# A change to a kernel

A Trainium2 kernel in Tile for eight cores. Each change is traced through the code before it is run; then its result is given, and at the end why.

## The inputs

From the reference program:

~~~python
kernel_name = 'mk_seq_postln_d1_jaxref_r4_957358'
~~~

The reference program's inputs, by name, type and shape, before any split over the cores:

~~~text
L0_attn_x: bfloat16 [16, 512, 256]
L0_attn_wq: bfloat16 [256, 256]
L0_attn_bq: bfloat16 [256]
L0_attn_wk: bfloat16 [256, 256]
L0_attn_bk: bfloat16 [256]
L0_attn_wv: bfloat16 [256, 256]
L0_attn_bv: bfloat16 [256]
L0_attn_wp: bfloat16 [256, 256]
L0_attn_bp: bfloat16 [256]
L0_ffn_gate_w: bfloat16 [32, 256]
L0_ffn_gate_up_w: bfloat16 [32, 256, 256]
L0_ffn_down_w: bfloat16 [32, 256, 128]
~~~

## The kernel

This version passes the check below.

~~~python
import numpy as np
import ml_dtypes
import concourse.bass as bass
from concourse import mybir
from concourse.kernels.custom_comms.mesh import tile_mesh_allgather_device
F32 = mybir.dt.float32
BF = mybir.dt.bfloat16
ACTF = mybir.ActivationFunctionType
ALU = mybir.AluOpType
AX = mybir.AxisListType
EPS = 1e-5
KAPPA = 0.02 * 16.0
C0 = 13.0
CAP = 64
NC = CAP // 16
Y_BUFS = 2
WARM = True
FR = 63.0 / 128.0
MAGIC = 12582912.0
F16 = mybir.dt.float16
U16 = mybir.dt.uint16
def input_shard_spec():
    return {"L0_attn_x": (("core_a", "core_b", "hbm"), None, None)}
def _tables():
    half = np.arange(8, dtype=np.float64)
    alpha = 1.0 / 10000.0 ** (2.0 * half / 16)
    ang = np.arange(512, dtype=np.float64)[None, :] * alpha[:, None]
    c, s = np.cos(ang), np.sin(ang)
    blk = np.concatenate([c, c, -s, s], 0)
    trig = np.tile(blk, (4, 1)).astype(np.float32)
    expand = np.zeros((128, 256), np.float32)
    for o in range(128):
        h, d = divmod(o, 16)
        base = (h // 4) * 128 + 32 * (h % 4)
        expand[o, base + d] = 1
        expand[o, base + 16 + (d + 8) % 16] = 1
    dq = np.zeros((128, 128), np.float32)
    dk = np.zeros((128, 128), np.float32)
    aq = np.zeros((128, 128), np.float32)
    for i in range(4):
        for d in range(16):
            for r in (d, 16 + d):
                dq[32 * i + r, 32 * i + d] = 0.25
                dk[32 * i + r, 32 * i + d] = 1
        aq[32 * i:32 * i + 32, 32 * i + 16] = -KAPPA / 16.0
    ident = np.eye(128, dtype=np.float32)
    tri = (np.arange(128)[:, None] <= np.arange(128)[None, :]).astype(np.float32)
    tristrict = (np.arange(128)[:, None] < np.arange(128)[None, :]).astype(np.float32)
    ones = np.ones((128, 128), np.float32)
    cb = np.concatenate([ident, tri, expand, dq, dk, aq, tristrict, ones], 1).astype(ml_dtypes.bfloat16)
    krow = np.zeros((128, 1), np.float32)
    krow[16::32] = 1
    p = np.arange(128)
    eoff = np.tile(np.tile(np.arange(32) * CAP + 1, 2)[None, :], (128, 1))
    mask16 = (p[:, None] // 16 == np.arange(8)[None, :])
    rsel = (p[:, None] % 16 == p[None, :] % 16)
    cf = np.concatenate([trig, krow, np.full((128, 4), -0.5), eoff, mask16, rsel], 1).astype(np.float32)
    ia = np.broadcast_to(np.arange(16)[None, :, None], (128, 16, 64)).reshape(128, -1)
    ib = np.broadcast_to(np.arange(NC)[None, :, None] - 64, (128, NC, 64)).reshape(128, -1)
    tk = np.broadcast_to(p[:, None, None] + 128 * np.arange(2)[None, :, None], (128, 2, 32)).reshape(128, -1)
    ch = np.concatenate([ia, ib, tk, rsel], 1).astype(np.float16)
    return cb, cf, ch
def kernel(tc, ins, outs):
    nc = tc.nc
    x, out = ins["L0_attn_x"], outs[0]
    cb_np, cf_np, ch_np = _tables()
    cb_d = nc.inline_tensor(cb_np, name="cb")
    cf_d = nc.inline_tensor(cf_np, name="cf")
    ch_d = nc.inline_tensor(ch_np, name="ch")
    from contextlib import ExitStack
    with ExitStack() as st:
        cp = st.enter_context(tc.tile_pool(name="cp", bufs=1))
        wk_ = st.enter_context(tc.tile_pool(name="wk", bufs=2))
        pp = st.enter_context(tc.tile_pool(name="pp", bufs=3))
        ps_s = st.enter_context(tc.tile_pool(name="ps_s", bufs=2, space=bass.MemoryType.PSUM))
        ps_m = st.enter_context(tc.tile_pool(name="ps_m", bufs=3, space=bass.MemoryType.PSUM))
        ps_y = st.enter_context(tc.tile_pool(name="ps_y", bufs=1, space=bass.MemoryType.PSUM))
        ps_a = st.enter_context(tc.tile_pool(name="ps_a", bufs=2, space=bass.MemoryType.PSUM))
        warm = cp.tile([128, 512], BF, name="warm")
        nc.vector.memset(warm[:], 0.0)
        wact = cp.tile([128, 8], BF, name="wact")
        nc.scalar.activation(wact[:], warm[:, 0:8], ACTF.Exp)
        for i in range(14):
            ps = ps_m.tile([128, 512], F32, name="mm")
            nc.tensor.matmul(ps[:], warm[:, 0:128], warm[:], start=True, stop=True)
        xT = []
        for b in range(2):
            xT.append(cp.tile([128, 2, 512], BF, name="xT%d" % b))
            if b == 0:
                nc.sync.dma_start_transpose(xT[b][:], x[b])
        cb = cp.tile([128, cb_np.shape[1]], BF, name="cbt")
        nc.scalar.dma_start(cb[:], cb_d[:, :])
        wn = {}
        for n in ("wq", "wk"):
            wn[n] = cp.tile([128, 2, 256], BF, name=n + "n")
            nc.scalar.dma_start(wn[n][:], ins["L0_attn_" + n][:, :].rearrange("(m p) c -> p m c", p=128))
        bcol = cp.tile([128, 3, 2], BF, name="bcol")
        for i, n in enumerate(("bq", "bk", "bv")):
            nc.gpsimd.dma_start(bcol[:, i, :], ins["L0_attn_" + n][:].rearrange("(m p) -> p m", p=128))
        cf = cp.tile([128, cf_np.shape[1]], F32, name="cft")
        nc.scalar.dma_start(cf[:], cf_d[:, :])
        wT = {}
        for n in ("wv", "wp"):
            wT[n] = cp.tile([128, 2, 256], BF, name=n + "T")
            nc.sync.dma_start_transpose(wT[n][:], ins["L0_attn_" + n][:, :])
        nc.sync.dma_start_transpose(xT[1][:], x[1])
        gT = cp.tile([128, 2, 32], BF, name="gT")
        nc.sync.dma_start_transpose(gT[:], ins["L0_ffn_gate_w"][:, :])
        res = cp.tile([128, 8, 256], BF, name="res")
        X = res
        for b in range(2):
            nc.scalar.dma_start(X[:, 4 * b:4 * b + 4, :], x[b].rearrange("(t p) c -> p t c", p=128))
        bpr = cp.tile([128, 256], BF, name="bpr")
        nc.gpsimd.dma_start(bpr[:], ins["L0_attn_bp"][:].unsqueeze(0).to_broadcast([128, 256]))
        ch = cp.tile([128, ch_np.shape[1]], F16, name="cht")
        nc.scalar.dma_start(ch[:], ch_d[:, :])
        guT = cp.tile([128, 2, 8192], BF, name="guT")
        dT = cp.tile([128, 1, 8192], BF, name="dT")
        for i in range(4):
            nc.sync.dma_start_transpose(guT[:, :, i * 2048:(i + 1) * 2048], ins["L0_ffn_gate_up_w"][8 * i:8 * i + 8].rearrange("e r c -> (e r) c"))
            nc.sync.dma_start_transpose(dT[:, :, i * 2048:(i + 1) * 2048], ins["L0_ffn_down_w"][8 * i:8 * i + 8].rearrange("e r c -> (e r) c"))
        o = [0]
        def cut(t, n):
            o[0] += n
            return t[:, o[0] - n:o[0]]
        ident, tri, expand, dq, dk, aq, tris, ones = [cut(cb, n) for n in (128, 128, 256, 128, 128, 128, 128, 128)]
        o[0] = 0
        trig, krow, mhalf, eoff, mask16, rsel = [cut(cf, n) for n in (512, 1, 4, 64, 8, 128)]
        o[0] = 0
        ia, ib, tk, rep16 = [cut(ch, n) for n in (1024, NC * 64, 64, 128)]
        wext = {}
        for n in ("wq", "wk"):
            wext[n] = cp.tile([128, 2, 512], BF, name=n + "x")
            for kc in range(2):
                ps = ps_m.tile([128, 512], F32, name="mm")
                for m in range(2):
                    nc.tensor.matmul(ps[:, m * 256:(m + 1) * 256], wn[n][:, m, kc * 128:(kc + 1) * 128], expand, start=True, stop=True)
                if kc == 0:
                    nc.vector.tensor_copy(wext[n][:, kc, :], ps[:])
                else:
                    nc.scalar.copy(wext[n][:, kc, :], ps[:])
        bext = cp.tile([128, 2, 4], F32, name="bext")
        for i in range(2):
            ps = ps_m.tile([128, 4], F32, name="mm")
            for g in range(4):
                nc.tensor.matmul(ps[:, g:g + 1], expand[:, (g % 2) * 128:(g % 2) * 128 + 128], bcol[:, i, g // 2:g // 2 + 1], start=True, stop=True)
            nc.vector.tensor_copy(bext[:, i, :], ps[:])
        def make_xr():
            bps = ps_m.tile([128, 256], F32, name="mm")
            for kc in range(2):
                nc.tensor.matmul(bps[:], bcol[:, 2, kc:kc + 1].to_broadcast([128, 128]), wT["wp"][:, kc, :], start=kc == 0, stop=kc == 1)
            brow = wk_.tile([128, 256], F32, name="brow", bufs=1)
            nc.vector.tensor_tensor(brow[:], bps[:], bpr[:], ALU.add)
            nc.vector.tensor_copy(BR[0:1, :], brow[0:1, :])
            bhi = wk_.tile([128, 256], BF, name="bhi", bufs=1)
            nc.vector.tensor_copy(bhi[:], brow[:])
            nc.vector.tensor_tensor(BR[32:33, :], brow[32:33, :], bhi[32:33, :], ALU.subtract)
        RL = cp.tile([128, 8, 16], F32, name="RL")
        OV = cp.tile([128, 4], F32, name="OV")
        res2 = cp.tile([128, 528], BF, name="res2")
        BR = cp.tile([128, 256], BF, name="BR")
        nc.gpsimd.memset(BR[:], 0.0)
        z = cp.tile([128, 8, 256], BF, name="z")
        zT = [xT[b][:].rearrange("p k s -> p (k s)").rearrange("p (s k) -> p s k", k=2) for b in range(2)]
        idx1 = [cp.tile([128, 8, 34], U16, name="idx1%d" % b) for b in range(4)]
        idx2 = [cp.tile([128, 2, 66], U16, name="idx2%d" % b) for b in range(4)]
        for b in range(4):
            nc.gpsimd.memset(idx1[b][:], 0)
            nc.gpsimd.memset(idx2[b][:], 0)
        def ln_stats(src):
            mv = wk_.tile([128, 2], F32, name="mv")
            bs = wk_.tile([128, 6], F32, name="bs")
            nc.vector.bn_stats(bs[:], src)
            nc.vector.bn_aggr(mv[:], bs[:])
            ve = wk_.tile([128, 1], F32, name="ve")
            nc.vector.tensor_scalar(ve[:], mv[:, 1:2], EPS, None, ALU.add)
            rs = wk_.tile([128, 1], F32, name="rs")
            nc.gpsimd.tensor_tensor(rs[:], ve[:], mhalf[:, 0:1], ALU.pow)
            return mv, rs
        def ln_apply(dst, src, mv, rs):
            nb = wk_.tile([128, 1], F32, name="nb")
            nc.vector.scalar_tensor_tensor(nb[:], mv[:, 0:1], -1.0, rs[:], ALU.mult, ALU.mult)
            nc.scalar.activation(dst, src, ACTF.Identity, scale=rs[:], bias=nb[:])
        rots, vas, prepped = {}, {}, set()
        def prep(b, safe=False):
            rot = {}
            va = wk_.tile([128, 4, 16, 17], BF, name="va")
            nc.gpsimd.memset(va[:, :, :, 16:17], 1.0)
            rots[b], vas[b] = rot, va
            for i, n in enumerate(("wq", "wk")):
                rot[n] = wk_.tile([128, 4, 512], BF, name="rot" + n)
            items = [(g, i) for g in range(4) for i in range(2)]
            qts = {}
            def proj(n_):
                g, i = items[n_]
                n = ("wq", "wk")[i]
                ps = ps_m.tile([128, 512], F32, name="mm")
                for kc in range(2):
                    nc.tensor.matmul(ps[:], wext[n][:, kc, g * 128:(g + 1) * 128], xT[b][:, kc, :], start=kc == 0, stop=kc == 1)
                qts[n_] = ps
            def mix(n_):
                g, i = items[n_]
                ps = qts[n_]
                qt = wk_.tile([128, 512], BF, name="qt", bufs=3)
                nc.vector.scalar_tensor_tensor(qt[:], ps[:], bext[:, i, g:g + 1], trig, ALU.add, ALU.mult)
                sq = None
                if i == 0 and not safe:
                    sq = wk_.tile([128, 512], BF, name="sq")
                    (nc.vector if b == 0 else nc.gpsimd).tensor_tensor(sq[:], qt[:], qt[:], ALU.mult)
                qts[n_] = (qt, sq)
            def rotate(n_):
                g, i = items[n_]
                qt, sq = qts[n_]
                ps2 = ps_m.tile([128, 512], F32, name="mm")
                if i == 0:
                    nc.tensor.matmul(ps2[:], dq, qt[:], start=True, stop=safe)
                    if not safe:
                        nc.tensor.matmul(ps2[:], aq, sq[:], start=False, stop=True)
                else:
                    nc.tensor.matmul(ps2[:], dk, qt[:], start=True, stop=True)
                qts[n_] = ps2
            def evac(n_):
                g, i = items[n_]
                ps2 = qts.pop(n_)
                if i == 0:
                    nc.scalar.copy(rot["wq"][:, g, :], ps2[:])
                else:
                    nc.scalar.activation(rot["wk"][:, g, :], ps2[:], ACTF.Identity, bias=krow)
            def vproj(t):
                ps = ps_a.tile([128, 256], F32, name="acc")
                for kc in range(2):
                    nc.tensor.matmul(ps[:], xT[b][:, kc, t * 128:(t + 1) * 128], wT["wv"][:, kc, :], start=kc == 0, stop=kc == 1)
                vps[t] = ps
            def vevac(t):
                nc.scalar.copy(va[:, t, :, 0:16], vps.pop(t)[:].rearrange("p (h d) -> p h d", d=16))
            vps = {}
            for n_ in range(11):
                if 0 <= n_ - 3:
                    evac(n_ - 3)
                if 0 <= n_ - 1 < 8:
                    mix(n_ - 1)
                if n_ < 8:
                    proj(n_)
                if 0 <= n_ - 2 < 8:
                    rotate(n_ - 2)
                if n_ % 2 == 1 and n_ < 8:
                    vproj(n_ // 2)
                elif n_ % 2 == 0 and 0 < n_ <= 8:
                    vevac(n_ // 2 - 1)
                yield
            prepped.add(b)
        ready = set()
        started, attended = set(), set()
        def attention(b, safe=False):
            rot, va = rots[b], vas[b]
            units = []
            for q in range(4):
                per = {0: 8, 1: 4, 2: 2, 3: 2}[q]
                for g0 in range(0, 4, per // 2):
                    for r0 in (0, 2):
                        hs = [4 * (g0 + g) + r0 + r for r in range(2) for g in range(per // 2)]
                        units.append((q, hs, g0 == 0 and r0 == 0, g0 + per // 2 == 4 and r0 == 2))
            yps_of = {}
            pend = []
            def scores(u):
                q, hs, _, _ = u
                per = len(hs)
                nk = q + 1
                stride = 1024 // per
                half = per // 2
                sps = [ps_s.tile([128, 512], F32, name="s") for d in range(2)]
                for d in range(2):
                    for k in range(half):
                        h = hs[d * half + k]
                        r = 32 * (h % 4)
                        for kb in range(nk):
                            o = k * stride + kb * 128
                            nc.tensor.matmul(sps[d][:, o:o + 128], rot["wk"][r:r + 32, h // 4, kb * 128:(kb + 1) * 128], rot["wq"][r:r + 32, h // 4, q * 128:(q + 1) * 128], start=True, stop=True)
                P = pp.tile([128, per, nk * 128], BF, name="P")
                for d in range(2):
                    nc.scalar.activation(P[:, d * half:(d + 1) * half, :], sps[d][:].rearrange("p (j c) -> p j c", j=half)[:, :, 0:nk * 128], ACTF.Exp, bias=-C0)
                return P
            def mask(u, P):
                q, per = u[0], len(u[1])
                nc.vector.tensor_tensor(P[:, :, q * 128:(q + 1) * 128], P[:, :, q * 128:(q + 1) * 128], tri.unsqueeze(1).to_broadcast([128, per, 128]), ALU.mult)
            def pv(u, P):
                q, hs, first, last = u
                nk = q + 1
                if first:
                    yps_of[q] = ps_y.tile([128, 16, 17], F32, name="yps")
                yps = yps_of[q]
                for j, h in enumerate(hs):
                    for kb in range(nk):
                        nc.tensor.matmul(yps[:, h, :], P[:, j, kb * 128:(kb + 1) * 128], va[:, kb, h, :], start=first and j == 0 and kb == 0, stop=kb == nk - 1, skip_group_check=True)
                if last:
                    tails.append([lambda: finish(q, yps), lambda: tail0(q), lambda: tail0b(q), lambda: tail1(q), lambda: tail1b(q), lambda: tail2(q), lambda: tail3(q), lambda: tail3b(q)])
            def finish(q, yps):
                rl = RL[:, 4 * b + q, :].unsqueeze(2)
                nc.vector.reciprocal(rl, yps[:, :, 16:17])
                ysb = wk_.tile([128, 16, 16], BF, name="ysb")
                nc.vector.tensor_tensor(ysb[:], yps[:, :, 0:16], rl.to_broadcast([128, 16, 16]), ALU.mult)
                hold[q] = ysb
            tails = []
            hold = {}
            def tail0(q):
                ysb = hold[q]
                yTp = ps_a.tile([128, 2, 128], BF, name="acc")
                for kc in range(2):
                    nc.tensor.transpose(yTp[:, kc, :], ysb[:, kc * 8:(kc + 1) * 8, :].rearrange("p h d -> p (h d)"), ident)
                hold[q] = yTp
            def tail0b(q):
                yTp = hold[q]
                yT = wk_.tile([128, 2, 128], BF, name="yT")
                nc.scalar.copy(yT[:], yTp[:])
                hold[q] = yT
            def tail1(q):
                yT = hold[q]
                pr = ps_a.tile([128, 256], F32, name="acc")
                nc.tensor.matmul(pr[:], ident, X[:, 4 * b + q, :], start=True, stop=False)
                nc.tensor.matmul(pr[:], ones, BR[:], start=False, stop=False)
                for kc in range(2):
                    nc.tensor.matmul(pr[:], yT[:, kc, :], wT["wp"][:, kc, :], start=False, stop=kc == 1)
                hold[q] = pr
            def tail1b(q):
                pr = hold[q]
                hold[q] = (pr,) + ln_stats(pr[:])
            def tail2(q):
                pr, mv, rs = hold[q]
                ln_apply(z[:, 4 * b + q, :], pr[:], mv, rs)
            def tail3(q):
                ps = ps_a.tile([128, 2, 128], BF, name="acc")
                for kc in range(2):
                    nc.tensor.transpose(ps[:, kc, :], z[:, 4 * b + q, kc * 128:(kc + 1) * 128], ident)
                hold[q] = ps
            def tail3b(q):
                ps = hold[q]
                nc.scalar.copy(zT[b][:, q * 128:(q + 1) * 128, :].rearrange("p t k -> p k t"), ps[:])
                ready.add(4 * b + q)
            def run_tail():
                run_tail_once()
                if not eactive:
                    run_tail_once()
            def run_tail_once():
                for tl in tails[:2]:
                    tl.pop(0)()
                if tails and not tails[0]:
                    tails.pop(0)
            if safe:
                for q in range(4):
                    yps = ps_y.tile([128, 16, 17], F32, name="yps")
                    nk = q + 1
                    for h in range(16):
                        r, g = 32 * (h % 4), h // 4
                        sp = ps_s.tile([128, 512], F32, name="s")
                        nc.tensor.matmul(sp[:, 0:nk * 128], rot["wq"][r:r + 32, g, q * 128:(q + 1) * 128], rot["wk"][r:r + 32, g, 0:nk * 128], start=True, stop=True)
                        nc.vector.scalar_tensor_tensor(sp[:, q * 128:nk * 128], tris, -1e30, sp[:, q * 128:nk * 128], ALU.mult, ALU.add)
                        nm = wk_.tile([128, 1], F32, name="nm")
                        nc.vector.reduce_max(nm[:], sp[:, 0:nk * 128], AX.X)
                        nc.vector.tensor_scalar(nm[:], nm[:], -1.0, None, ALU.mult)
                        P = pp.tile([128, 512], BF, name="P")
                        nc.scalar.activation(P[:, 0:nk * 128], sp[:, 0:nk * 128], ACTF.Exp, bias=nm[:])
                        pt = ps_m.tile([128, 512], BF, name="mm")
                        for kb in range(nk):
                            nc.tensor.transpose(pt[:, kb * 128:(kb + 1) * 128], P[:, kb * 128:(kb + 1) * 128], ident)
                        PT = pp.tile([128, 512], BF, name="P")
                        nc.vector.tensor_copy(PT[:, 0:nk * 128], pt[:, 0:nk * 128])
                        for kb in range(nk):
                            nc.tensor.matmul(yps[:, h, :], PT[:, kb * 128:(kb + 1) * 128], va[:, kb, h, :], start=h == 0 and kb == 0, stop=kb == nk - 1, skip_group_check=True)
                    finish(q, yps)
                    for f in (tail0, tail0b, tail1, tail1b, tail2, tail3, tail3b):
                        f(q)
                return
            pend = []
            for u in units + [None, None]:
                if pend:
                    mask(*pend[-1]) if u is not None or len(pend) == 2 else None
                if u is not None:
                    started.add(4 * b + u[0] - 1)
                    P = scores(u)
                if len(pend) == 2 or u is None:
                    pv(*pend.pop(0))
                if u is not None:
                    pend.append((u, P))
                run_tail()
                yield
            attended.add(b)
            while tails:
                run_tail()
                yield
        state = {}
        def route(u):
            b, par = u // 2, u % 2
            st_ = state[u] = {}
            zu = zT[b][:, par * 256:(par + 1) * 256, :]
            lg = ps_a.tile([128, 2, 32], F32, name="acc")
            for t in range(2):
                for kc in range(2):
                    nc.tensor.matmul(lg[:, t, :], zu[:, t * 128:(t + 1) * 128, kc], gT[:, kc, :], start=kc == 0, stop=kc == 1)
            yield
            lgs = wk_.tile([128, 2, 32], F32, name="lgs")
            nc.scalar.copy(lgs[:], lg[:])
            yield
            t8 = wk_.tile([128, 2, 8], F32, name="t8")
            sel = wk_.tile([128, 2, 32], F32, name="sel")
            M = wk_.tile([128, 2, 32], BF, name="M")
            for t in range(2):
                nc.vector.max(t8[:, t, :], lgs[:, t, :])
            for t in range(2):
                nc.vector.match_replace(sel[:, t, :], t8[:, t, :], lgs[:, t, :], -3e38)
            nc.vector.tensor_tensor(M[:], sel[:], lgs[:], ALU.not_equal)
            ls = wk_.tile([128, 2, 32], F32, name="ls")
            nc.vector.tensor_tensor(ls[:], lgs[:], t8[:, :, 0:1].to_broadcast([128, 2, 32]), ALU.subtract)
            yield
            posp = ps_a.tile([128, 64], F32, name="acc")
            nc.tensor.matmul(posp[:], tris, M[:].rearrange("p t e -> p (t e)"), start=True, stop=True)
            ex = wk_.tile([128, 2, 32], F32, name="ex")
            nc.scalar.activation(ex[:], ls[:], ACTF.Exp)
            yield
            pos = wk_.tile([128, 64], F32, name="pos")
            nc.scalar.copy(pos[:], posp[:])
            wm = wk_.tile([128, 2, 32], F32, name="wm")
            nc.vector.tensor_tensor(wm[:], ex[:], M[:], ALU.mult)
            sm = wk_.tile([128, 2], F32, name="sm")
            nc.vector.reduce_sum(sm[:], wm[:], AX.X)
            nc.vector.reciprocal(sm[:], sm[:])
            nc.vector.tensor_tensor(wm[:], wm[:], sm[:].unsqueeze(2).to_broadcast([128, 2, 32]), ALU.mult)
            yield
            c = wk_.tile([128, 64], F32, name="c")
            Mf = M[:].rearrange("p t e -> p (t e)")
            nc.vector.tensor_scalar(c[:], pos[:], 1.0 / 16, -7.5 / 16, ALU.mult, ALU.add)
            nc.vector.tensor_scalar(c[:], c[:], MAGIC, MAGIC, ALU.add, ALU.subtract)
            rm = wk_.tile([128, 64], F16, name="rm")
            nc.vector.scalar_tensor_tensor(rm[:], c[:], -16.0, pos[:], ALU.mult, ALU.add)
            cm = wk_.tile([128, 64], F16, name="cm")
            nc.vector.scalar_tensor_tensor(cm[:], Mf, -64.0, c[:], ALU.mult, ALU.add)
            junk = wk_.tile([128, 64], F32, name="junk")
            nc.vector.scalar_tensor_tensor(junk[:], pos[:], CAP - 0.5, Mf, ALU.is_gt, ALU.mult, accum_out=OV[:, u:u + 1])
            A = wk_.tile([128, 16, 64], F16, name="A")
            nc.vector.tensor_tensor(A[:], ia.rearrange("p (r e) -> p r e", r=16), rm[:].unsqueeze(1).to_broadcast([128, 16, 64]), ALU.is_equal)
            B = wk_.tile([128, NC, 64], F16, name="B")
            nc.vector.tensor_tensor(B[:], ib.rearrange("p (r e) -> p r e", r=NC), cm[:].unsqueeze(1).to_broadcast([128, NC, 64]), ALU.is_equal)
            nc.vector.tensor_tensor(B[:], B[:], tk.unsqueeze(1).to_broadcast([128, NC, 64]), ALU.mult)
            yield
            ip = ps_a.tile([16, 32, 2, NC], F32, name="acc")
            for e in range(32):
                for t in range(2):
                    nc.tensor.matmul(ip[:, e, t, :], A[:, :, t * 32 + e], B[:, :, t * 32 + e], start=e == 0 and t == 0, stop=True, skip_group_check=True)
                if e in (10, 21):
                    yield
            key = wk_.tile([128, 2, 32], F32, name="key")
            keyf = key[:].rearrange("p t e -> p (t e)")
            nc.vector.tensor_tensor(keyf, pos[:], eoff, ALU.add)
            nc.vector.scalar_tensor_tensor(key[:], wm[:], FR, key[:], ALU.mult, ALU.add)
            nc.vector.tensor_tensor(key[:], key[:], M[:], ALU.mult)
            yield
            i16 = wk_.tile([16, 64 * NC], F16, name="i16")
            nc.scalar.copy(i16[:], ip[:].rearrange("p e t c -> p (e t c)"))
            k8 = wk_.tile([128, 2, 8], F32, name="k8")
            for t in range(2):
                nc.vector.max(k8[:, t, :], key[:, t, :])
            s8 = wk_.tile([128, 2, 8], F32, name="s8")
            nc.vector.tensor_scalar(s8[:], k8[:], MAGIC, MAGIC + 1, ALU.add, ALU.subtract)
            w8 = wk_.tile([128, 2, 8], F32, name="w8")
            nc.vector.scalar_tensor_tensor(w8[:], k8[:], -1.0, s8[:], ALU.add, ALU.subtract)
            wb = wk_.tile([128, 2, 8], BF, name="wb", bufs=4)
            nc.vector.tensor_scalar(wb[:], w8[:], 0.5 / FR, None, ALU.mult)
            D = wk_.tile([128, 16, 8], F32, name="D")
            nc.vector.tensor_tensor(D[:], s8[:].rearrange("p t j -> p (t j)").unsqueeze(2).to_broadcast([128, 16, 8]), mask16.unsqueeze(1).to_broadcast([128, 16, 8]), ALU.mult)
            yield
            ipr = ps_a.tile([128, 64 * NC], F32, name="acc")
            nc.tensor.matmul(ipr[:], rep16[0:16, :], i16[:], start=True, stop=True)
            ip2 = ps_a.tile([128, 128], F32, name="acc")
            nc.tensor.matmul(ip2[:], rsel, D[:].rearrange("p a c -> p (a c)"), start=True, stop=True)
            yield
            nc.vector.tensor_copy(idx1[u][:, :, 0:32], ipr[:].rearrange("p (i c) -> p i c", c=32))
            nc.vector.tensor_copy(idx2[u][:, :, 0:64], ip2[:].rearrange("p (t c) -> p t c", t=2))
            st_["w8"] = wb
            routed.add(u)
            yield
        def new_y():
            return wk_.tile([128, 128 * CAP + 128], BF, name="y", bufs=Y_BUFS)
        routed, done, combined, eactive = set(), set(), set(), set()
        def stream_e():
            xgs, ys = {}, {}
            def gather(u, i):
                if (u, i) in xgs:
                    return
                b, par = u // 2, u % 2
                zu = zT[b][:, par * 256:(par + 1) * 256, :]
                xg = xgs[u, i] = wk_.tile([128, 516, 2], BF, name="xg", bufs=8)
                nc.gpsimd.indirect_copy(xg[:].rearrange("p s k -> p (s k)").bitcast(F32), zu.rearrange("p s k -> p (s k)").bitcast(F32), idx1[u][:, i, 0:33], i_know_this_is_slow=True)
            def gu(u, t, i):
                xi = xgs[u, i]
                gp = ps_m.tile([128, 2, 4, 64], F32, name="mm")
                if WARM:
                    nc.tensor.matmul(gp[:].rearrange("p m v s -> p (m v s)"), ident, guT[:, 0, 0:512], start=True, stop=True)
                for m in range(2):
                    for v in range(4):
                        e = 4 * i + v
                        s0 = v * 128 + t * 64
                        for kc in range(2):
                            nc.tensor.matmul(gp[:, m, v, :], guT[:, kc, e * 256 + m * 128:e * 256 + (m + 1) * 128], xi[:, s0:s0 + 64, kc], start=kc == 0, stop=kc == 1)
                th = wk_.tile([128, 4, 64], BF, name="th")
                nc.scalar.activation(th[:], gp[:, 0, :, :], ACTF.Tanh, scale=0.5)
                return gp, th
            def glu(gp, th):
                a1 = wk_.tile([128, 4, 64], BF, name="a1")
                nc.vector.scalar_tensor_tensor(a1[:], th[:], 1.0, gp[:, 0, :, :], ALU.add, ALU.mult)
                h = wk_.tile([128, 4, 64], BF, name="h", bufs=3)
                nc.vector.tensor_tensor(h[:], a1[:], gp[:, 1, :, :], ALU.mult)
                return h
            def down(u, t, i, h):
                op = ps_m.tile([128, 2, 4 * CAP], F32, name="mm")
                for m in range(2):
                    for v in range(4):
                        e = 4 * i + v
                        nc.tensor.matmul(op[:, m, v * CAP:(v + 1) * CAP], dT[:, 0, e * 256 + m * 128:e * 256 + (m + 1) * 128], h[:, v, :], start=True, stop=True)
                return op
            def store(u, t, i, op):
                dst = ys[u][:, t, 4 * i * CAP:(4 * i + 4) * CAP, :].rearrange("p s m -> p m s")
                nc.scalar.copy(dst, op[:])
            items = [(u, t, i) for u in range(4) for t in range(2) for i in range(8)]
            n = 0
            q1 = q2 = q3 = None
            while n < len(items) or q1 or q2 or q3:
                nq2 = (q1[0], glu(*q1[1])) if q1 else None
                if q3:
                    store(*q3[0], q3[1])
                    if q3[0][2] == 7:
                        done.add(q3[0][:2])
                q1 = None
                if n < len(items) and items[n][0] in routed and (items[n][0] < 2 or (items[n][0] - 2, 1) in combined):
                    u, t, i = items[n]
                    if t == 0 and i == 0:
                        yt = new_y()[:, 0:128 * CAP].rearrange("p (t s k) -> p t s k", t=2, k=2)
                        ys[u] = state[u]["y"] = yt
                    if t == 0:
                        for k in range(i, min(i + 4, 8)):
                            gather(u, k)
                    q1 = ((u, t, i), gu(u, t, i))
                    if t == 1 and u + 1 in routed and i >= 1:
                        gather(u + 1, i - 1)
                    n += 1
                    eactive.add(1)
                q3 = (q2[0], down(*q2[0], q2[1])) if q2 else None
                q2 = nq2
                yield
        def combine(u, t):
            y, w8 = state[u]["y"], state[u]["w8"]
            pace = 0 if (u, t) == (3, 1) else 3
            yg = wk_.tile([128, 2, 516, 2], BF, name="yg")
            for i in range(2):
                nc.gpsimd.indirect_copy(yg[:, i].rearrange("p s k -> p (s k)").bitcast(F32), y[:, t].rearrange("p s k -> p (s k)").bitcast(F32), idx2[u][:, t, 32 * i:32 * i + 33], i_know_this_is_slow=True)
                yield
            combined.add((u, t))
            for _ in range(pace):
                yield
            yw = wk_.tile([128, 1024, 2], BF, name="yw", bufs=1)
            po = None
            for i in range(2):
                wp_ = ps_a.tile([128, 512], F32, name="acc")
                for j in range(4):
                    nc.tensor.matmul(wp_[:, j * 128:(j + 1) * 128], w8[:, t, 4 * i + j:4 * i + j + 1].to_broadcast([128, 128]), ident, start=True, stop=True)
                yield
                nc.vector.tensor_tensor(yw[:, 512 * i:512 * i + 512, :], yg[:, i, 0:512, :], wp_[:].unsqueeze(2).to_broadcast([128, 512, 2]), ALU.mult)
            yield
            po = ps_a.tile([128, 2, 128], F32, name="acc")
            pof = po[:].rearrange("p k c -> p (k c)")
            nc.tensor.matmul(pof, ident, z[:, 2 * u + t, :], start=True, stop=False, skip_group_check=True)
            for kc in range(2):
                for j in range(8):
                    nc.tensor.matmul(po[:, kc, :], yw[:, j * 128:(j + 1) * 128, kc], ident, start=False, stop=j == 7, skip_group_check=True)
            yield
            mv, rs = ln_stats(pof)
            yield
            ln_apply(res2[:, t * 256:(t + 1) * 256] if u == 2 else res[:, 2 * u + t, :], pof, mv, rs)
            yield
        every = [nc.dram_tensor("every%d" % b, [8, 128, 1024], BF) for b in range(2)]
        mine = [nc.dram_tensor("mine%d" % b, [128, 1024], BF) for b in range(2)]
        groups = [list(range(8))]
        def send(b):
            nc.sync.dma_start(mine[b][:, :], res[:, 4 * b:4 * b + 4, :].rearrange("p t c -> p (t c)"))
            tile_mesh_allgather_device(tc, every[b][:, :, :], mine[b][:, :], replica_groups=groups)
            for r in range(8):
                eng = nc.sync if r % 2 == 0 else nc.scalar
                eng.dma_start(out[2 * r + b].rearrange("(t p) c -> p t c", p=128), every[b][r].rearrange("p (t c) -> p t c", c=256))
        land = {}
        def send_unit(u):
            if u == 2:
                land["t"] = new_y()
            n = 528 if u == 2 else 512
            o_ = 0 if u == 2 else 8 * 528
            dst = land["t"][:, o_:o_ + 8 * n].rearrange("p (r f) -> p r f", r=8)
            src = res2[:] if u == 2 else res[:, 6:8, :].rearrange("p t c -> p (t c)")
            tile_mesh_allgather_device(tc, dst, src, "R P F -> S P R F", replica_groups=groups)
            ov = out.rearrange("(r b) (s t p) c -> b s p r t c", b=2, s=2, p=128)[1, u % 2]
            for t in range(2):
                for i in range(2):
                    eng = nc.sync if i == 0 else nc.scalar
                    eng.dma_start(ov[:, 4 * i:4 * i + 4, t, :], dst[:, 4 * i:4 * i + 4, t * 256:(t + 1) * 256])
            return dst
        def local_flag():
            ok = wk_.tile([128, 128], F32, name="ok", bufs=1)
            rlf = RL[:].rearrange("p t h -> p (t h)")
            cnt = wk_.tile([128, 3], F32, name="cnt", bufs=1)
            nc.vector.tensor_scalar(ok[:], rlf, 1e30, None, ALU.is_lt)
            nc.vector.scalar_tensor_tensor(ok[:], rlf, 1e-30, ok[:], ALU.is_gt, ALU.mult, accum_out=cnt[:, 0:1])
            nc.vector.reduce_sum(cnt[:, 1:2], OV[:], AX.X)
            nc.vector.tensor_tensor(cnt[:, 2:3], cnt[:, 1:2], cnt[:, 0:1], ALU.subtract)
            nc.vector.tensor_scalar(res2[:, 512:528], cnt[:, 2:3].to_broadcast([128, 16]), -127.5, None, ALU.is_gt)
        def global_flag(dst):
            fs = wk_.tile([128, 8, 1], F32, name="fs", bufs=1)
            nc.vector.tensor_copy(fs[:], dst[:, :, 512:513])
            f1 = wk_.tile([128, 1], BF, name="f1", bufs=1)
            nc.vector.reduce_max(f1[:], fs[:].rearrange("p r o -> p (r o)"), AX.X)
            fp = ps_a.tile([128, 1], F32, name="acc")
            nc.tensor.matmul(fp[:], ones, f1[:], start=True, stop=True)
            fi = wk_.tile([128, 1], mybir.dt.int32, name="fi", bufs=1)
            nc.vector.tensor_scalar(fi[:], fp[:], 0.5, None, ALU.is_gt)
            return fi
        def safe_moe(b):
            cps = ps_m.tile([32, 512], BF, name="mm")
            for t in range(4):
                lg = ps_a.tile([128, 32], F32, name="acc")
                for kc in range(2):
                    nc.tensor.matmul(lg[:], zT[b][:, t * 128:(t + 1) * 128, kc], gT[:, kc, :], start=kc == 0, stop=kc == 1)
                lgs = wk_.tile([128, 2, 32], F32, name="lgs")
                l0, sel = lgs[:, 0, :], lgs[:, 1, :]
                nc.vector.tensor_copy(l0, lg[:])
                t8 = wk_.tile([128, 2, 8], F32, name="t8")
                nc.vector.max(t8[:, 0, :], l0)
                nc.vector.match_replace(sel, t8[:, 0, :], l0, -3e38)
                nc.vector.tensor_tensor(sel, sel, l0, ALU.not_equal)
                ex = wk_.tile([128, 2, 32], F32, name="ex")
                nc.vector.tensor_scalar(ex[:, 0, :], l0, t8[:, 0, 0:1], None, ALU.subtract)
                nc.scalar.activation(ex[:, 0, :], ex[:, 0, :], ACTF.Exp)
                nc.vector.tensor_tensor(ex[:, 0, :], ex[:, 0, :], sel, ALU.mult)
                sm = wk_.tile([128, 2], F32, name="sm")
                nc.vector.reduce_sum(sm[:, 0:1], ex[:, 0, :], AX.X)
                nc.vector.reciprocal(sm[:, 0:1], sm[:, 0:1])
                M = wk_.tile([128, 2, 32], BF, name="M")
                nc.vector.tensor_scalar(M[:, 0, :], ex[:, 0, :], sm[:, 0:1], 0.5, ALU.mult, ALU.mult)
                nc.tensor.transpose(cps[:, t * 128:(t + 1) * 128], M[:, 0, :], ident)
            cT = wk_.tile([128, 512], BF, name="qt", bufs=3)
            nc.vector.memset(cT[:], 0.0)
            nc.vector.tensor_copy(cT[0:32, :], cps[:])
            yt = new_y()
            accf = yt[:, 0:2048].bitcast(F32)
            accb = yt[:, 2048:3072]
            nc.vector.memset(accf, 0.0)
            for e in range(32):
                gu_ = []
                for m in range(2):
                    p_ = ps_m.tile([128, 512], F32, name="mm")
                    for kc in range(2):
                        nc.tensor.matmul(p_[:], guT[:, kc, e * 256 + m * 128:e * 256 + (m + 1) * 128], zT[b][:, :, kc], start=kc == 0, stop=kc == 1)
                    gu_.append(p_)
                wp_ = ps_a.tile([128, 512], F32, name="acc")
                nc.tensor.matmul(wp_[:], ident[:, e:e + 1].to_broadcast([128, 128]), cT[:], start=True, stop=True)
                h = pp.tile([128, 512], BF, name="P")
                nc.scalar.activation(h[:], gu_[0][:], ACTF.Tanh, scale=0.5)
                nc.vector.scalar_tensor_tensor(h[:], h[:], 1.0, gu_[0][:], ALU.add, ALU.mult)
                nc.vector.tensor_tensor(h[:], h[:], gu_[1][:], ALU.mult)
                nc.vector.tensor_tensor(h[:], h[:], wp_[:], ALU.mult)
                for m in range(2):
                    op = ps_s.tile([128, 512], F32, name="s")
                    nc.tensor.matmul(op[:], dT[:, 0, e * 256 + m * 128:e * 256 + (m + 1) * 128], h[:], start=True, stop=True)
                    nc.vector.tensor_tensor(accf[:, m * 512:(m + 1) * 512], accf[:, m * 512:(m + 1) * 512], op[:], ALU.add)
            nc.vector.tensor_copy(accb, accf)
            for t in range(4):
                ps = ps_a.tile([128, 256], F32, name="acc")
                nc.tensor.matmul(ps[:], ident, z[:, 4 * b + t, :], start=True, stop=False, skip_group_check=True)
                for kc in range(2):
                    nc.tensor.matmul(ps[:, kc * 128:(kc + 1) * 128], accb[:, kc * 512 + t * 128:kc * 512 + (t + 1) * 128], ident, start=False, stop=True, skip_group_check=True)
                mv, rs = ln_stats(ps[:])
                ln_apply(res[:, 4 * b + t, :], ps[:], mv, rs)
        def recompute():
            for b in range(2):
                nc.sync.dma_start(res[:, 4 * b:4 * b + 4, :], x[b].rearrange("(t p) c -> p t c", p=128))
                ps = ps_m.tile([128, 2, 512], BF, name="mm")
                for t in range(4):
                    for kc in range(2):
                        nc.tensor.transpose(ps[:, kc, t * 128:(t + 1) * 128], res[:, 4 * b + t, kc * 128:(kc + 1) * 128], ident)
                nc.vector.tensor_copy(xT[b][:], ps[:])
                drain(prep(b, safe=True))
                drain(attention(b, safe=True))
                safe_moe(b)
            for b in range(2):
                send(b)
        def drain(*gens, fast=None):
            gens = list(gens)
            while gens:
                for g_ in list(gens):
                    try:
                        next(g_)
                        if g_ is fast and not eactive:
                            next(g_)
                    except StopIteration:
                        gens.remove(g_)
        def stream_a():
            yield from attention(0)
            while 1 not in prepped:
                yield
            yield from attention(1)
        def stream_p():
            while 1 not in started:
                yield
            yield from prep(1)
        def stream_r():
            for u in range(4):
                while not {2 * u, 2 * u + 1} <= ready:
                    yield
                if u == 1:
                    nc.sync.dma_start(every[0][0][:, 0:2], cb[:, 0:2])
                yield from route(u)
        flagged, finished = [], set()
        def stream_c(t):
            for u in range(4):
                while (u, t) not in done or (t == 1 and (u, 0) not in combined):
                    yield
                yield from combine(u, t)
                finished.add((u, t))
                if {(u, 0), (u, 1)} <= finished:
                    if u == 1:
                        send(0)
                    elif u == 2:
                        local_flag()
                        flagged.append(send_unit(2))
                    elif u == 3:
                        send_unit(3)
        drain(prep(0))
        make_xr()
        r_ = stream_r()
        drain(stream_a(), stream_e(), stream_p(), r_, stream_c(0), stream_c(1), fast=r_)
        fi = global_flag(flagged[0])
        bad = nc.values_load(fi[0:1, 0:1], min_val=0, max_val=1)
        with tc.If(bad > 0):
            recompute()
~~~

## The check

Each version is built for the chip and then run in the instruction-level simulator with its race detector on. The run must end, and the outputs must be finite and agree with the reference within bounds. A version can fail by a data race, a semaphore race, a deadlock, NaN or inf, wrong values, a read of memory that it has not written, or a refusal by the build. The simulator fills memory that was never written with NaN and refuses most reads of bytes that still belong to an earlier tile. Tile gives a tile its slot at its first write; tiles of one tag take their slots in the order in which the code first writes them, while other ready work may be reordered; a deadlock over slots is found when the kernel is built.

## Change 1, to the kernel above

~~~diff
--- before.py
+++ after.py
@@ -489,92 +489,112 @@
                 zu = zT[b][:, par * 256:(par + 1) * 256, :]
                 xg = xgs[u, i] = wk_.tile([128, 516, 2], BF, name="xg", bufs=8)
                 nc.gpsimd.indirect_copy(xg[:].rearrange("p s k -> p (s k)").bitcast(F32), zu.rearrange("p s k -> p (s k)").bitcast(F32), idx1[u][:, i, 0:33], i_know_this_is_slow=True)
-            def gu(u, t, i):
-                xi = xgs[u, i]
-                gp = ps_m.tile([128, 2, 4, 64], F32, name="mm")
+            def gu(u, k):
+                xi = xgs[u, k // 2]
+                gp = ps_m.tile([128, 2, 2, 128], F32, name="mm")
                 if WARM:
                     nc.tensor.matmul(gp[:].rearrange("p m v s -> p (m v s)"), ident, guT[:, 0, 0:512], start=True, stop=True)
                 for m in range(2):
-                    for v in range(4):
-                        e = 4 * i + v
-                        s0 = v * 128 + t * 64
+                    for v in range(2):
+                        e = 2 * k + v
+                        s0 = (e % 4) * 128
                         for kc in range(2):
-                            nc.tensor.matmul(gp[:, m, v, :], guT[:, kc, e * 256 + m * 128:e * 256 + (m + 1) * 128], xi[:, s0:s0 + 64, kc], start=kc == 0, stop=kc == 1)
-                th = wk_.tile([128, 4, 64], BF, name="th")
+                            nc.tensor.matmul(gp[:, m, v, :], guT[:, kc, e * 256 + m * 128:e * 256 + (m + 1) * 128], xi[:, s0:s0 + 128, kc], start=kc == 0, stop=kc == 1)
+                th = wk_.tile([128, 2, 128], BF, name="th")
                 nc.scalar.activation(th[:], gp[:, 0, :, :], ACTF.Tanh, scale=0.5)
                 return gp, th
             def glu(gp, th):
-                a1 = wk_.tile([128, 4, 64], BF, name="a1")
+                a1 = wk_.tile([128, 2, 128], BF, name="a1")
                 nc.vector.scalar_tensor_tensor(a1[:], th[:], 1.0, gp[:, 0, :, :], ALU.add, ALU.mult)
-                h = wk_.tile([128, 4, 64], BF, name="h", bufs=3)
+                h = wk_.tile([128, 2, 128], BF, name="h", bufs=3)
                 nc.vector.tensor_tensor(h[:], a1[:], gp[:, 1, :, :], ALU.mult)
                 return h
-            def down(u, t, i, h):
-                op = ps_m.tile([128, 2, 4 * CAP], F32, name="mm")
+            def down(u, k, h):
+                op = ps_m.tile([128, 2, 2, 2, CAP], F32, name="mm")
                 for m in range(2):
-                    for v in range(4):
-                        e = 4 * i + v
-                        nc.tensor.matmul(op[:, m, v * CAP:(v + 1) * CAP], dT[:, 0, e * 256 + m * 128:e * 256 + (m + 1) * 128], h[:, v, :], start=True, stop=True)
+                    for v in range(2):
+                        e = 2 * k + v
+                        nc.tensor.matmul(op[:, m, :, v, :], dT[:, 0, e * 256 + m * 128:e * 256 + (m + 1) * 128], h[:, v, :].rearrange("p (t s) -> p t s", t=2), start=True, stop=True)
                 return op
-            def store(u, t, i, op):
-                dst = ys[u][:, t, 4 * i * CAP:(4 * i + 4) * CAP, :].rearrange("p s m -> p m s")
-                nc.scalar.copy(dst, op[:])
-            items = [(u, t, i) for u in range(4) for t in range(2) for i in range(8)]
+            def store(u, k, op):
+                for t in range(2):
+                    dst = ys[u][:, t, 2 * k * CAP:(2 * k + 2) * CAP, :].rearrange("p s m -> p m s")
+                    nc.scalar.copy(dst, op[:, :, t, :, :].rearrange("p m v s -> p m (v s)"))
+            items = [(u, k) for u in range(4) for k in range(16)]
             n = 0
             q1 = q2 = q3 = None
             while n < len(items) or q1 or q2 or q3:
                 nq2 = (q1[0], glu(*q1[1])) if q1 else None
                 if q3:
                     store(*q3[0], q3[1])
-                    if q3[0][2] == 7:
-                        done.add(q3[0][:2])
+                    if q3[0][1] == 15:
+                        done.add(q3[0][0])
                 q1 = None
-                if n < len(items) and items[n][0] in routed and (items[n][0] < 2 or (items[n][0] - 2, 1) in combined):
-                    u, t, i = items[n]
-                    if t == 0 and i == 0:
-                        yt = new_y()[:, 0:128 * CAP].rearrange("p (t s k) -> p t s k", t=2, k=2)
-                        ys[u] = state[u]["y"] = yt
-                    if t == 0:
-                        for k in range(i, min(i + 4, 8)):
-                            gather(u, k)
-                    q1 = ((u, t, i), gu(u, t, i))
-                    if t == 1 and u + 1 in routed and i >= 1:
-                        gather(u + 1, i - 1)
+                if n < len(items) and items[n][0] in routed and (items[n][0] < 2 or items[n][0] - 2 in combined):
+                    u, k = items[n]
+                    if k == 0:
+                        ys[u] = state[u]["y"] = new_y()[:, 0:128 * CAP].rearrange("p (t s k) -> p t s k", t=2, k=2)
+                    for i in range(k // 2, min(k // 2 + 4, 8)):
+                        gather(u, i)
+                    q1 = ((u, k), gu(u, k))
+                    if u + 1 in routed and k >= 9 and k % 2 == 1:
+                        gather(u + 1, (k - 9) // 2)
                     n += 1
                     eactive.add(1)
                 q3 = (q2[0], down(*q2[0], q2[1])) if q2 else None
                 q2 = nq2
                 yield
-        def combine(u, t):
+        def combine(u):
             y, w8 = state[u]["y"], state[u]["w8"]
-            pace = 0 if (u, t) == (3, 1) else 3
-            yg = wk_.tile([128, 2, 516, 2], BF, name="yg")
-            for i in range(2):
-                nc.gpsimd.indirect_copy(yg[:, i].rearrange("p s k -> p (s k)").bitcast(F32), y[:, t].rearrange("p s k -> p (s k)").bitcast(F32), idx2[u][:, t, 32 * i:32 * i + 33], i_know_this_is_slow=True)
-                yield
-            combined.add((u, t))
-            for _ in range(pace):
-                yield
-            yw = wk_.tile([128, 1024, 2], BF, name="yw", bufs=1)
-            po = None
-            for i in range(2):
+            pace = 0 if u == 3 else 2
+            ygs, wps = {}, {}
+            def fetch(t, i):
+                if i == 0:
+                    ygs[t] = wk_.tile([128, 2, 516, 2], BF, name="yg")
+                nc.gpsimd.indirect_copy(ygs[t][:, i].rearrange("p s k -> p (s k)").bitcast(F32), y[:, t].rearrange("p s k -> p (s k)").bitcast(F32), idx2[u][:, t, 32 * i:32 * i + 33], i_know_this_is_slow=True)
+            def spread(t, i):
                 wp_ = ps_a.tile([128, 512], F32, name="acc")
                 for j in range(4):
                     nc.tensor.matmul(wp_[:, j * 128:(j + 1) * 128], w8[:, t, 4 * i + j:4 * i + j + 1].to_broadcast([128, 128]), ident, start=True, stop=True)
-                yield
-                nc.vector.tensor_tensor(yw[:, 512 * i:512 * i + 512, :], yg[:, i, 0:512, :], wp_[:].unsqueeze(2).to_broadcast([128, 512, 2]), ALU.mult)
-            yield
-            po = ps_a.tile([128, 2, 128], F32, name="acc")
-            pof = po[:].rearrange("p k c -> p (k c)")
-            nc.tensor.matmul(pof, ident, z[:, 2 * u + t, :], start=True, stop=False, skip_group_check=True)
-            for kc in range(2):
-                for j in range(8):
-                    nc.tensor.matmul(po[:, kc, :], yw[:, j * 128:(j + 1) * 128, kc], ident, start=False, stop=j == 7, skip_group_check=True)
-            yield
-            mv, rs = ln_stats(pof)
-            yield
-            ln_apply(res2[:, t * 256:(t + 1) * 256] if u == 2 else res[:, 2 * u + t, :], pof, mv, rs)
-            yield
+                wps[i] = wp_
+            def weigh(t, i, yw):
+                nc.vector.tensor_tensor(yw[:, 512 * i:512 * i + 512, :], ygs[t][:, i, 0:512, :], wps[i][:].unsqueeze(2).to_broadcast([128, 512, 2]), ALU.mult)
+            fetch(0, 0)
+            if u == 3:
+                fetch(0, 1)
+                fetch(1, 0)
+                fetch(1, 1)
+                combined.add(u)
+            else:
+                yield
+                fetch(0, 1)
+            for _ in range(pace):
+                yield
+            for t in range(2):
+                yw = wk_.tile([128, 1024, 2], BF, name="yw", bufs=1)
+                spread(t, 0)
+                if t == 0 and u != 3:
+                    fetch(1, 0)
+                yield
+                weigh(t, 0, yw)
+                spread(t, 1)
+                yield
+                weigh(t, 1, yw)
+                if t == 0 and u != 3:
+                    fetch(1, 1)
+                    combined.add(u)
+                yield
+                po = ps_a.tile([128, 2, 128], F32, name="acc")
+                pof = po[:].rearrange("p k c -> p (k c)")
+                nc.tensor.matmul(pof, ident, z[:, 2 * u + t, :], start=True, stop=False, skip_group_check=True)
+                for kc in range(2):
+                    for j in range(8):
+                        nc.tensor.matmul(po[:, kc, :], yw[:, j * 128:(j + 1) * 128, kc], ident, start=False, stop=j == 7, skip_group_check=True)
+                yield
+                mv, rs = ln_stats(pof)
+                yield
+                ln_apply(res2[:, t * 256:(t + 1) * 256] if u == 2 else res[:, 2 * u + t, :], pof, mv, rs)
+                yield
         every = [nc.dram_tensor("every%d" % b, [8, 128, 1024], BF) for b in range(2)]
         mine = [nc.dram_tensor("mine%d" % b, [128, 1024], BF) for b in range(2)]
         groups = [list(range(8))]
@@ -693,7 +713,7 @@
                 for g_ in list(gens):
                     try:
                         next(g_)
-                        if g_ is fast and not eactive:
+                        if g_ is fast:
                             next(g_)
                     except StopIteration:
                         gens.remove(g_)
@@ -714,24 +734,22 @@
                     nc.sync.dma_start(every[0][0][:, 0:2], cb[:, 0:2])
                 yield from route(u)
         flagged, finished = [], set()
-        def stream_c(t):
+        def stream_c():
             for u in range(4):
-                while (u, t) not in done or (t == 1 and (u, 0) not in combined):
+                while u not in done:
                     yield
-                yield from combine(u, t)
-                finished.add((u, t))
-                if {(u, 0), (u, 1)} <= finished:
-                    if u == 1:
-                        send(0)
-                    elif u == 2:
-                        local_flag()
-                        flagged.append(send_unit(2))
-                    elif u == 3:
-                        send_unit(3)
+                yield from combine(u)
+                if u == 1:
+                    send(0)
+                elif u == 2:
+                    local_flag()
+                    flagged.append(send_unit(2))
+                elif u == 3:
+                    send_unit(3)
         drain(prep(0))
         make_xr()
         r_ = stream_r()
-        drain(stream_a(), stream_e(), stream_p(), r_, stream_c(0), stream_c(1), fast=r_)
+        drain(stream_a(), stream_e(), stream_p(), r_, stream_c(), fast=r_)
         fi = global_flag(flagged[0])
         bad = nc.values_load(fi[0:1, 0:1], min_val=0, max_val=1)
         with tc.If(bad > 0):
~~~

### Trace

1. Hunks in order.
   - `gu`: takes one pair of experts `k` and all 128 slots; `gp` becomes [128,2,2,128] on tag `mm`. `th`, `a1`, `h` become [128,2,128].
   - `down`: `op` becomes [128,2,2,2,64]; the matmul output is strided and the moving operand is a rearranged `h`.
   - `store`: two copies, one per `t`.
   - `items`: 64 entries `(u, k)`; `done` and `combined` now hold plain `u`. The gather lookahead is rewritten.
   - `combine(u)`: handles both halves; tags `yg` (2), `yw` (1), `acc` (2).
   - `drain`: steps the route twice per round at all times.
   - `stream_c`: one stream instead of two.

2. Does `gu` pick the right columns? The old column was `v * 128 + t * 64` for expert 4i+v, so each expert owned 128 columns of its `xg`, t-major. The new one reads `xgs[u, k // 2]` at `(e % 4) * 128`.
   - k=0: experts 0,1 at 0 and 128. k=7: 14,15 in gather 3, at 256 and 384. k=15: 30,31 in gather 7, at 256 and 384.

   These are the same columns, read as 128 at once. `gp` is 2*2*128 = 512 fp32, one bank. Each kc pair is adjacent (`start=kc == 0`, `stop=kc == 1`), so a later start in that bank clears only bits of closed groups. The Trainium skill's PSUM page says a start clears bits and not data, so finished columns survive.

3. Does `down` write what `store` reads? `op` strides are m 256, t 128, v 64, s 1; the total is 512 fp32, one bank. The output `op[:, m, :, v, :]` is [128,2,64] with step 128, and the operand `h[:, v, :].rearrange("p (t s) -> p t s", t=2)` has that same shape. Every matmul is start and stop together, on disjoint columns. In `store`, (v s) merges because 64*2 = 128 is contiguous. The destination `2 * k * CAP:(2 * k + 2) * CAP` covers 0..127 at k=0, 896..1023 at k=7 and 1920..2047 at k=15. All 2048 slots of both `t` are filled, in the order in which `idx2` addresses them. PSUM is read by ScalarE and the write is to SBUF, which is legal.

4. The E pipeline by hand: trip T runs `gu(n)`; T+1 `glu(n)`; T+2 `down(n)`; T+3 `store(n)`. The tuples unpack: `glu(*q1[1])` gets (gp, th), and `down(*q2[0], q2[1])` gets (u, k, h). `h` with three slots: `glu(n)` needs h(n-3), read by `down(n-3)`, which is written out at T-1. The `mm` readers (tanh, glu, store) need no later `mm` tile, so three slots cannot close a cycle, with `prep(1)` interleaved too: `mix(n)` needs the `qt` read by `rotate(n-3)`, written out earlier.

5. Can `xg` with 8 slots be overrun? At k=0 gathers 0..3 are issued, at k=2 gather 4, at k=8 gather 7. For the next unit, k=9, 11, 13, 15 issue 0, 1, 2, 3 if routed. Gather (u+1,0) replaces (u,0), whose readers are k=0,1; gather (u+1,3) at k=15 replaces (u,3), read at k=6,7. If routing arrives late, say just before k=15, gather 3 goes first, then 0,1,2 at k=0; the slots it takes still have all their readers behind it. `if (u, i) in xgs` prevents doubles. Each prefetch is behind `u + 1 in routed`, so `idx1` is already written.

6. `y` with two slots: unit 2 begins only when `items[n][0] - 2 in combined`. For u≠3 `combined.add(u)` follows `fetch(1, 1)`, the fourth and last read of y. No reader of y0 is therefore written out after y2's first store. `combine(u)` starts only after `done.add` at k==15, so the fetches follow all stores.

7. `yg`: `fetch(t, 0)` creates it and `fetch(t, 1)` fills its other half. For u<3, `fetch(1, 0)` follows `spread(0, 0)`, and both halves precede `weigh(1, ...)`. Its slot last held the previous unit's t=1, weighed before `combine` returned. For u=3 all four fetches use two tiles, both free of pending readers. `yw` with one slot: t=1's first `weigh` follows t=0's `po` matmuls. The 0:512 reads fall within the gathered columns.

8. Can `acc` deadlock at two slots? `spread(t, 1)` comes after `weigh(t, 0)`, so in code order the combine holds one `acc` tile at a time. A `wp_` is released by a `weigh` needing only `yg`, already fetched, and the `yw` slot, freed by an earlier `po`. `po` is released by the layer norm, which takes no `acc`. Route and tails also feed readers that need no later `acc` tile; `ip`'s remaining matmuls need only A and B. No cycle appears.

9. The double step of the route: does code order still put OV and RL before `local_flag`? OV[:, 3] is written in `route(3)`, but nothing printed in `stream_c` waits for it, so rounds must be counted. Roughly: unit 0 is routed near round 17, unit 1 near 37, unit 2 near 53. Tail q=3 of the second half is ready near 63, so `route(3)` writes OV near 66. E finishes unit 2 near 72, and `combine(2)` takes about 15 rounds, to 87. The margin is about 20 rounds. The last RL is written before 63.

10. `land`: unit 3's first store falls near round 73, before `send_unit(2)` near 87, so `land` takes y2's slot after its fetches. Were the order reversed, `land` would take y1's free slot and y3 that of y2. Either way `global_flag` reads live bytes.

11. Do the loops end? E waits on `routed` and on `items[n][0] - 2 in combined`; C waits on `done`; both advance. A `StopIteration` from the second `next` is caught by the same `try`. The send order is still 0, then units 2 and 3. Rows of `res` are overwritten in `combine` only after their tails read X, since routing waits for `ready`. The allgather helper's body is left out; its calls are unchanged.

12. Weighing: tile sizes keep their bytes, indices agree, and no slot cycle or early read was found. The riskiest new access is the reuse of y's slot by unit 2 against the delayed `fetch(1, 1)`, closed by `combined.add(u)` after it. Second is the unguarded OV read, closed only by round counts. The forecast is a pass.

Verdict before the run: it passes the check (chance of passing: 86 in 100).

### Result

The version passed the check.

## Why change 1 passed

A near version deadlocked:

~~~text
concourse.bass_interp.DeadlockException: Deadlock detected!
Tile yw_3957 (needed by I-3969, InstTensorTensor from kernel.py::564) is waiting for a slot of tag 'yw' (without tag= or offset=, a tile's tag is its name) of pool 'wk' (bufs=1); all of that tag's slots are held by yw_3951.
Tile acc_3977 (needed by I-3978, InstMatmult from kernel.py::568) is waiting for a slot of tag 'acc' (without tag= or offset=, a tile's tag is its name) of pool 'ps_a' (bufs=2); all of that tag's slots are held by acc_3958, acc_3970.
If the tiles on a line above must be live at the same time, raise bufs= for their tag or give some of them another tag.
[cut]
~~~

From that version to this one:

~~~diff
--- before.py
+++ after.py
@@ -529,7 +529,7 @@
                     store(*q3[0], q3[1])
                     if q3[0][1] == 15:
-                        done.update({(q3[0][0], 0), (q3[0][0], 1)})
+                        done.add(q3[0][0])
                 q1 = None
-                if n < len(items) and items[n][0] in routed and (items[n][0] < 2 or (items[n][0] - 2, 1) in combined):
+                if n < len(items) and items[n][0] in routed and (items[n][0] < 2 or items[n][0] - 2 in combined):
                     u, k = items[n]
                     if k == 0:
@@ -545,34 +545,55 @@
                 q2 = nq2
                 yield
-        def combine(u, t):
+        def combine(u):
             y, w8 = state[u]["y"], state[u]["w8"]
-            pace = 0 if (u, t) == (3, 1) else 3
-            yg = wk_.tile([128, 2, 516, 2], BF, name="yg")
-            for i in range(2):
-                nc.gpsimd.indirect_copy(yg[:, i].rearrange("p s k -> p (s k)").bitcast(F32), y[:, t].rearrange("p s k -> p (s k)").bitcast(F32), idx2[u][:, t, 32 * i:32 * i + 33], i_know_this_is_slow=True)
-                yield
-            combined.add((u, t))
-            for _ in range(pace):
-                yield
-            yw = wk_.tile([128, 1024, 2], BF, name="yw", bufs=1)
-            po = None
-            for i in range(2):
+            pace = 0 if u == 3 else 2
+            ygs, wps = {}, {}
+            def fetch(t, i):
+                if i == 0:
+                    ygs[t] = wk_.tile([128, 2, 516, 2], BF, name="yg")
+                nc.gpsimd.indirect_copy(ygs[t][:, i].rearrange("p s k -> p (s k)").bitcast(F32), y[:, t].rearrange("p s k -> p (s k)").bitcast(F32), idx2[u][:, t, 32 * i:32 * i + 33], i_know_this_is_slow=True)
+            def spread(t, i):
                 wp_ = ps_a.tile([128, 512], F32, name="acc")
                 for j in range(4):
                     nc.tensor.matmul(wp_[:, j * 128:(j + 1) * 128], w8[:, t, 4 * i + j:4 * i + j + 1].to_broadcast([128, 128]), ident, start=True, stop=True)
-                yield
-                nc.vector.tensor_tensor(yw[:, 512 * i:512 * i + 512, :], yg[:, i, 0:512, :], wp_[:].unsqueeze(2).to_broadcast([128, 512, 2]), ALU.mult)
-            yield
-            po = ps_a.tile([128, 2, 128], F32, name="acc")
-            pof = po[:].rearrange("p k c -> p (k c)")
-            nc.tensor.matmul(pof, ident, z[:, 2 * u + t, :], start=True, stop=False, skip_group_check=True)
-            for kc in range(2):
-                for j in range(8):
-                    nc.tensor.matmul(po[:, kc, :], yw[:, j * 128:(j + 1) * 128, kc], ident, start=False, stop=j == 7, skip_group_check=True)
-            yield
-            mv, rs = ln_stats(pof)
-            yield
-            ln_apply(res2[:, t * 256:(t + 1) * 256] if u == 2 else res[:, 2 * u + t, :], pof, mv, rs)
-            yield
+                wps[i] = wp_
+            def weigh(t, i, yw):
+                nc.vector.tensor_tensor(yw[:, 512 * i:512 * i + 512, :], ygs[t][:, i, 0:512, :], wps[i][:].unsqueeze(2).to_broadcast([128, 512, 2]), ALU.mult)
+            fetch(0, 0)
+            if u == 3:
+                fetch(0, 1)
+                fetch(1, 0)
+                fetch(1, 1)
+                combined.add(u)
+            else:
+                yield
+                fetch(0, 1)
+            for _ in range(pace):
+                yield
+            for t in range(2):
+                yw = wk_.tile([128, 1024, 2], BF, name="yw", bufs=1)
+                spread(t, 0)
+                if t == 0 and u != 3:
+                    fetch(1, 0)
+                yield
+                weigh(t, 0, yw)
+                spread(t, 1)
+                yield
+                weigh(t, 1, yw)
+                if t == 0 and u != 3:
+                    fetch(1, 1)
+                    combined.add(u)
+                yield
+                po = ps_a.tile([128, 2, 128], F32, name="acc")
+                pof = po[:].rearrange("p k c -> p (k c)")
+                nc.tensor.matmul(pof, ident, z[:, 2 * u + t, :], start=True, stop=False, skip_group_check=True)
+                for kc in range(2):
+                    for j in range(8):
+                        nc.tensor.matmul(po[:, kc, :], yw[:, j * 128:(j + 1) * 128, kc], ident, start=False, stop=j == 7, skip_group_check=True)
+                yield
+                mv, rs = ln_stats(pof)
+                yield
+                ln_apply(res2[:, t * 256:(t + 1) * 256] if u == 2 else res[:, 2 * u + t, :], pof, mv, rs)
+                yield
         every = [nc.dram_tensor("every%d" % b, [8, 128, 1024], BF) for b in range(2)]
         mine = [nc.dram_tensor("mine%d" % b, [128, 1024], BF) for b in range(2)]
@@ -714,22 +735,20 @@
                 yield from route(u)
         flagged, finished = [], set()
-        def stream_c(t):
+        def stream_c():
             for u in range(4):
-                while (u, t) not in done or (t == 1 and (u, 0) not in combined):
+                while u not in done:
                     yield
-                yield from combine(u, t)
-                finished.add((u, t))
-                if {(u, 0), (u, 1)} <= finished:
-                    if u == 1:
-                        send(0)
-                    elif u == 2:
-                        local_flag()
-                        flagged.append(send_unit(2))
-                    elif u == 3:
-                        send_unit(3)
+                yield from combine(u)
+                if u == 1:
+                    send(0)
+                elif u == 2:
+                    local_flag()
+                    flagged.append(send_unit(2))
+                elif u == 3:
+                    send_unit(3)
         drain(prep(0))
         make_xr()
         r_ = stream_r()
-        drain(stream_a(), stream_e(), stream_p(), r_, stream_c(0), stream_c(1), fast=r_)
+        drain(stream_a(), stream_e(), stream_p(), r_, stream_c(), fast=r_)
         fi = global_flag(flagged[0])
         bad = nc.values_load(fi[0:1, 0:1], min_val=0, max_val=1)
~~~

The weakest place is the one-slot `yw` next to the two-slot `acc`. Both `t` halves of a unit become ready together at `k == 15`, so what keeps this right is the single `stream_c()` with `yield from combine(u)`. Inside it, t=1's first `weigh` is written after t=0's `po` matmuls, the last readers of the earlier `yw`.

The near version released both halves with `done.update(...)` and still ran `stream_c(0), stream_c(1)`, whose combines overlapped. The printed ids fit u=3: with `pace` 0, half t=1 reaches `yw` one round before t=0. Its tile is then yw_3951 and t=0's is yw_3957. Half t=0 fills acc_3958 and acc_3970, whose only readers write yw_3957, I-3969 being the first. Half t=1's `po`, acc_3977, finds no slot, and its matmuls after I-3978 (which itself reads `z`) are what would free yw_3951. That closes the cycle.

The rule comes from the message: a first write waits while all slots of its tag are held. The overlapping lines also stand in the passing kernel before the change. There `done.add(q3[0][:2])` released the halves eight E trips apart, so t=0's `po` was written before t=1 reached its `yw`.

On a chip. No chip run of this version is shown, and a pass in the simulator leaves that open.

The trace in hindsight. The forecast was right. Step 7 ("t=1's first `weigh` follows t=0's `po` matmuls") and step 8 ("holds one `acc` tile at a time") decided it, and they name the two tags of the near version's deadlock. Recounted: the `xg` columns, the 512-element banks, the gathers at k=9 to 15, and 15 yields in `combine` for u=2. Step 12 ranked `y`'s slot as riskiest; the near run shows `yw` with `acc` was the tighter place. The result settles step 9's doubt, since OV was written before `local_flag` read it. Step 11 left the allgather body unseen, though its calls are unchanged.

To carry over. When a change makes two interleaved generators ready at the same time, check every tag they share: one may hold the last slot of one tag while the other holds all slots of a second. Write the first writes out in round order, including any unit with a different `pace`.
